# A change to a kernel

A Trainium2 kernel in Tile for eight cores. Each change is traced through the code before it is run; then its result is given, and at the end why.

## The inputs

From the reference program:

~~~python
kernel_name = 'mk_adaln_d1_jaxref_r8_79fd5a'
_drawn_inputs = setup_float32
def setup_float32(seed: int=0):
    np.random.seed(seed)
    _w = jnp.asarray
    def _L0_attn_setup():
        import jax, jax.numpy as jnp
        import numpy as np
        B, S, E = (2, 256, 128)
        H, W_SIZE = (16, 128)
        D = E // H
        key = jax.random.key(0)
        ks = jax.random.split(key, 7)
        std = 1.0 / np.sqrt(E)
        return {'x': jax.random.normal(ks[0], (B, S, E), dtype=jnp.float32), 'Wq': jax.random.normal(ks[1], (E, E), dtype=jnp.float32) * std, 'bq': jax.random.normal(ks[2], (E,), dtype=jnp.float32) * std, 'Wk': jax.random.normal(ks[3], (E, E), dtype=jnp.float32) * std, 'bk': jax.random.normal(ks[4], (E,), dtype=jnp.float32) * std, 'Wv': jax.random.normal(ks[5], (E, E), dtype=jnp.float32) * std, 'bv': jax.random.normal(ks[6], (E,), dtype=jnp.float32) * std}
    _L0_attn_in = _L0_attn_setup()
    def _L0_ffn_setup():
        import jax, jax.numpy as jnp
        import numpy as np
        D_MODEL = 128
        N_EXPERTS = 8
        TOP_K = 2
        FFN_HIDDEN = 4 * D_MODEL
        key = jax.random.key(0)
        ks = jax.random.split(key, 6)
        def xavier(k, shape):
            fan_in, fan_out = (shape[-2], shape[-1])
            lim = jnp.sqrt(6.0 / (fan_in + fan_out))
            return jax.random.uniform(k, shape, jnp.float32, -lim, lim)
        x = jax.random.normal(ks[0], (4, 256, D_MODEL), jnp.float32)
        w_gate = xavier(ks[1], (N_EXPERTS, D_MODEL))
        W1 = xavier(ks[2], (N_EXPERTS, D_MODEL, FFN_HIDDEN))
        b1 = jnp.zeros((N_EXPERTS, FFN_HIDDEN), jnp.float32)
        W2 = xavier(ks[3], (N_EXPERTS, FFN_HIDDEN, D_MODEL))
        b2 = jnp.zeros((N_EXPERTS, D_MODEL), jnp.float32)
        return {'x': x, 'w_gate': w_gate, 'W1': W1, 'b1': b1, 'W2': W2, 'b2': b2}
    _L0_ffn_in = _L0_ffn_setup()
    _L0_c = _w((lambda *s: np.random.randn(*s).astype(np.float32) * 0.05)(32, 128))
    _L0_wmod = _w((lambda *s: np.random.randn(*s).astype(np.float32) * 0.05)(128, 6 * 128) * 128 ** (-0.5))
    _d = {'L0_attn_x': _L0_attn_in['x'], 'L0_attn_Wq': _L0_attn_in['Wq'], 'L0_attn_bq': _L0_attn_in['bq'], 'L0_attn_Wk': _L0_attn_in['Wk'], 'L0_attn_bk': _L0_attn_in['bk'], 'L0_attn_Wv': _L0_attn_in['Wv'], 'L0_attn_bv': _L0_attn_in['bv'], 'L0_ffn_w_gate': _L0_ffn_in['w_gate'], 'L0_ffn_W1': _L0_ffn_in['W1'], 'L0_ffn_b1': _L0_ffn_in['b1'], 'L0_ffn_W2': _L0_ffn_in['W2'], 'L0_ffn_b2': _L0_ffn_in['b2'], 'L0_c': _L0_c, 'L0_wmod': _L0_wmod}
    _x0 = _d['L0_attn_x']
    _d['L0_attn_x'] = jax.random.normal(jax.random.fold_in(jax.random.key(0), 1), (32, 256, 128), dtype=_x0.dtype)
    del _x0
    return _d
def setup_float32(seed=0):
    import zlib
    import numpy as np
    out = dict(_drawn_inputs(seed))
    spreads = {'L0_ffn_b1': (0.0, 0.764), 'L0_ffn_b2': (0.0, 0.611)}
    factors = {'L0_attn_bq': 8.0, 'L0_attn_bk': 8.0, 'L0_attn_bv': 8.0}
    for name, (base, spread) in spreads.items():
        noise = np.random.default_rng([zlib.crc32(name.encode()), seed]).standard_normal(out[name].shape)
        drawn = base * np.exp(spread * noise) if base else spread * noise
        out[name] = jnp.asarray(drawn.astype(out[name].dtype))
    for name, factor in factors.items():
        out[name] = (out[name] * factor).astype(out[name].dtype)
    return out
def setup_inputs():
    return {k: jnp.asarray(v).astype(jnp.bfloat16) for k, v in setup_float32(0).items()}
~~~

## The kernel

This version passes the check below.

~~~python
import concourse.bass as bass
from concourse import mybir
from concourse.bass import MemoryType
F32 = mybir.dt.float32
BF16 = mybir.dt.bfloat16
I32 = mybir.dt.int32
ALU = mybir.AluOpType
ACTF = mybir.ActivationFunctionType
ENG = mybir.EngineType
AXX = mybir.AxisListType.X
NB = 4
S = 256
E = 128
H = 16
D = 8
NX = 8
HC = 4
SCALE = float(D) ** -0.5
LIMIT = 128
def input_shard_spec():
    shard = ("core_a", "core_b", "hbm")
    return {"L0_attn_x": (shard, None, None), "L0_c": (shard, None)}
def kernel(tc, ins, outs):
    nc = tc.nc
    x, out = ins["L0_attn_x"], outs[0]
    with (
        tc.sbuf_pool(name="const", bufs=1) as cp,
        tc.sbuf_pool(name="work", bufs=2) as wp,
        tc.sbuf_pool(name="probs", bufs=7) as pp,
        tc.sbuf_pool(name="gel", bufs=10) as gp,
        tc.psum_pool(name="ps_s", bufs=3) as ps_s,
        tc.psum_pool(name="ps_o", bufs=1) as ps_o,
        tc.psum_pool(name="ps_t", bufs=1) as ps_t,
    ):
        xn = cp.tile([128, 2, NB, E], BF16, name="xn")
        xr = cp.tile([128, NB, 2, E], BF16, name="xr")
        c_sb = cp.tile([NB, E], BF16, name="c_sb")
        wq_sb = cp.tile([128, 3, E], BF16, name="wq_sb")
        wmod_sb = cp.tile([128, 6, E], BF16, name="wmod_sb")
        w1_sb = cp.tile([128, NX, 512], BF16, name="w1_sb")
        w2_sb = cp.tile([128, NX * HC, E], BF16, name="w2_sb")
        b1_sb = cp.tile([NX * HC, 128], BF16, name="b1_sb")
        b2_sb = cp.tile([NX, E], BF16, name="b2_sb")
        wg_sb = cp.tile([NX, E], BF16, name="wg_sb")
        b16 = cp.tile([16, 3, D], BF16, name="b16")
        xv = x.rearrange("b (i p) e -> i p b e", p=128)
        nc.sync.dma_start(out=xn[:, 0], in_=xv[0])
        nc.scalar.dma_start(out=c_sb[:], in_=ins["L0_c"][:, :])
        nc.scalar.dma_start(out=wmod_sb[:], in_=ins["L0_wmod"].rearrange("k (n e) -> k n e", n=6))
        for i, n in ((1, "k"), (0, "q"), (2, "v")):
            nc.sync.dma_start(out=b16[:, i, :], in_=ins["L0_attn_b" + n].rearrange("(g d) -> g d", d=D))
            nc.sync.dma_start(out=wq_sb[:, i, :], in_=ins["L0_attn_W" + n][:, :])
        nc.sync.dma_start(out=xn[:, 1], in_=xv[1])
        nc.sync.dma_start(out=xr[:], in_=x.rearrange("b (p r) e -> p b r e", r=2))
        nc.sync.dma_start(out=wg_sb[:], in_=ins["L0_ffn_w_gate"][:, :])
        nc.sync.dma_start(out=b1_sb[:], in_=ins["L0_ffn_b1"].rearrange("e (h p) -> (e h) p", p=128))
        nc.sync.dma_start(out=b2_sb[:], in_=ins["L0_ffn_b2"][:, :])
        nc.sync.dma_start(out=w1_sb[:], in_=ins["L0_ffn_W1"].rearrange("e d h -> d e h"))
        nc.sync.dma_start(out=w2_sb[:], in_=ins["L0_ffn_W2"].rearrange("e (h p) d -> p (e h) d", p=128))
        ident = cp.tile([128, 128], BF16, name="ident")
        nc.gpsimd.memset(ident[:], 0.0)
        nc.gpsimd.affine_select(out=ident[:], in_=ident[:], pattern=[[-1, 128]], compare_op=ALU.not_equal, fill=1.0, base=0, channel_multiplier=1)
        warm = cp.tile([128, 512], BF16, name="warm")
        nc.vector.memset(warm[:], 0.0)
        scr = cp.tile([128, 1], F32, name="scr")
        nc.scalar.activation(scr[:], warm[:, 0:1], ACTF.Exp)
        wpad = cp.tile([128, 3, 16, 32], BF16, name="wpad")
        nc.vector.memset(wpad[:], 0.0)
        bpad = cp.tile([16, 3, 4, 32], BF16, name="bpad")
        nc.vector.memset(bpad[:], 0.0)
        e16 = cp.tile([16, 16, 64], BF16, name="e16")
        nc.vector.memset(e16[:], 0.0)
        nc.gpsimd.affine_select(out=e16[:], in_=e16[:], pattern=[[-1, 16], [0, 64]], compare_op=ALU.not_equal, fill=1.0, base=0, channel_multiplier=1)
        half8 = cp.tile([128, 8], F32, name="half8")
        nc.vector.memset(half8[:], -0.5)
        ones1 = cp.tile([128, 1], BF16, name="ones1")
        nc.vector.memset(ones1[:], 1.0)
        vT = cp.tile([128, S, H], BF16, name="vT")
        qT = cp.tile([128, S, H], BF16, name="qT")
        kT = cp.tile([128, S, H], BF16, name="kT")
        v_sb = cp.tile([128, NB, H, 2, 9], BF16, name="v_sb")
        m01 = cp.tile([128, 2, S], F32, name="m01")
        ms = tc.manual_schedule(engines={ENG.PE, ENG.Activation, ENG.DVE, ENG.Pool})
        ms.__enter__()
        in_s = [True]
        def tps(dtype=F32, shape=(128, 512), name="t"):
            if in_s[0]:
                return ps_s.tile(list(shape), dtype, name=name, tag="s")
            return ps_t.tile(list(shape), dtype, name=name, tag="t")
        def dummy(n, ap):
            for _ in range(n):
                nc.tensor.matmul(ap, warm[:, 0:128], warm[:], start=True, stop=True)
        warm_ps = ps_o.tile([128, 512], F32, name="warm_ps", tag="o")
        dummy(5, warm_ps[:])
        pc = tps(BF16, (128, 8), name="p_c")
        nc.tensor.transpose(pc[:, 0:NB], c_sb[:], ident[0:NB, 0:NB])
        th_ = cp.tile([128, NB], F32, name="th_")
        nc.scalar.activation(th_[:], pc[:, 0:NB], ACTF.Tanh, scale=0.5)
        silu2 = cp.tile([128, NB], BF16, name="silu2")
        def stats2(srcs, tag):
            n = len(srcs)
            st = wp.tile([128, n, 6], F32, name="st", tag="st" + tag)
            mv = wp.tile([128, n, 2], F32, name="mv", tag="mv" + tag)
            rs = wp.tile([128, n], F32, name="rs", tag="rs" + tag)
            for i, s in enumerate(srcs):
                nc.vector.bn_stats(st[:, i, :], s)
            for i in range(n):
                nc.vector.bn_aggr(mv[:, i, :], st[:, i, :])
            nc.vector.tensor_scalar(rs[:], mv[:, :, 1], 1e-5, None, ALU.add)
            return mv, rs
        def rsqrt(rs):
            n = rs.shape[1]
            nc.gpsimd.tensor_tensor(rs[:], rs[:], half8[:, 0:n], ALU.pow)
        def weight_T(i):
            p = tps(BF16, (128, 128), name="p_w")
            nc.tensor.transpose(p[:], wq_sb[:, i, :], ident[:])
            return p
        pk = weight_T(1)
        nc.scalar.copy(wpad[:, 1, :, 0:D], pk[:].rearrange("p (g d) -> p g d", d=D))
        pq = weight_T(0)
        nc.scalar.copy(wpad[:, 0, :, 0:D], pq[:].rearrange("p (g d) -> p g d", d=D))
        dummy(2, warm_ps[:])
        ln0 = []
        for k in range(2):
            ln0.append(stats2([xn[:, 0, b, :] for b in (2 * k, 2 * k + 1)], "a%d" % k))
            rsqrt(ln0[k][1])
            if k == 0:
                nc.vector.scalar_tensor_tensor(silu2[:], th_[:], 1.0, pc[:, 0:NB], ALU.add, ALU.mult)
        pm = tps(F32, (128, 6, NB), name="pm")
        for n in range(6):
            nc.tensor.matmul(pm[:, n, :], wmod_sb[:, n, :], silu2[:], start=True, stop=True)
        dummy(2, warm_ps[:])
        mod = cp.tile([128, 6, NB], F32, name="mod")
        bsp = cp.tile([128, 3, 16], F32, name="bsp")
        def bias_pad(i):
            nc.vector.tensor_copy(bpad[:, i, :, 0:D], b16[:, i, :][:, None, :].to_broadcast([16, 4, D]))
        def bias_setup():
            pbs = tps(F32, (128, 3, 16), name="p_bs")
            for i in (0, 1, 2):
                nc.tensor.matmul(pbs[:, i, :], bpad[:, i].rearrange("g c d -> g (c d)"), ident[0:16, 0:16], start=True, stop=True)
            nc.vector.tensor_copy(bsp[:], pbs[:])
        def late_consts():
            nc.gpsimd.memset(v_sb[:, :, :, :, 8:9], 1.0)
            nc.gpsimd.memset(m01[:], 1.0)
            nc.gpsimd.affine_select(out=m01[:], in_=m01[:], pattern=[[-1, 2], [1, S]], compare_op=ALU.is_ge, fill=0.0, base=128, channel_multiplier=-2)
            nc.gpsimd.affine_select(out=m01[:], in_=m01[:], pattern=[[1, 2], [-1, S]], compare_op=ALU.is_gt, fill=0.0, base=128, channel_multiplier=2)
        hT = cp.tile([128, NB, S], BF16, name="hT")
        def ln1_z(th, k, mv, rs):
            z = wp.tile([128, 2, E], BF16, name="z1", tag="z1%d" % k)
            for i in range(2):
                nc.vector.tensor_scalar(z[:, i, :], xn[:, th, 2 * k + i, :], mv[:, i, 0:1], rs[:, i : i + 1], ALU.subtract, ALU.mult)
            return z
        def ln1_T(z):
            p = tps(BF16, (128, 2, 128), name="p_z")
            for i in range(2):
                nc.tensor.transpose(p[:, i, :], z[:, i, :], ident[:])
            return p
        def ln1_evac(th, k, p, act):
            for i in range(2):
                b = 2 * k + i
                dst = hT[:, b, th * 128 : th * 128 + 128]
                if act:
                    nc.scalar.activation(dst, p[:, i, :], ACTF.Identity, scale=mod[:, 1, b : b + 1], bias=mod[:, 0, b : b + 1])
                else:
                    nc.vector.tensor_scalar(dst, p[:, i, :], mod[:, 1, b : b + 1], mod[:, 0, b : b + 1], ALU.mult, ALU.add)
        bias_pad(1)
        z0 = ln1_z(0, 0, *ln0[0])
        nc.vector.tensor_scalar(mod[:], pm[:], 0.5, None, ALU.mult)
        nc.vector.tensor_scalar(mod[:, 1::3, :], mod[:, 1::3, :], 1.0, None, ALU.add)
        bias_pad(0)
        bias_pad(2)
        z1 = ln1_z(0, 1, *ln0[1])
        in_s[0] = False
        pk0 = [ps_t.tile([128, 8, 64], F32, name="p_k0", tag="t"), ps_o.tile([128, 8, 64], F32, name="p_k1", tag="o")]
        in_s[0] = True
        QKV = (qT, kT, vT)
        def spread_mm(p, i, tq, gh, first):
            for gi in range(8):
                for c in range(NB):
                    nc.tensor.matmul(p[32 * c : 32 * c + 32, gi, :], wpad[:, i, gh * 8 + gi, :], hT[:, c, tq * 64 : tq * 64 + 64], start=first, stop=first or gi == 7)
        def bias_mm(p, i, gh):
            for c in range(NB):
                nc.tensor.matmul(p[32 * c : 32 * c + 32].rearrange("p g t -> p (g t)"), bpad[:, i, c, :], e16[:, gh * 8 : gh * 8 + 8, :].rearrange("p g t -> p (g t)"), start=True, stop=False)
        def spread_out(p, i, tq, gh, eng):
            dst = QKV[i][:, tq * 64 : tq * 64 + 64, gh * 8 : gh * 8 + 8].rearrange("p t g -> p g t")
            if eng == "a":
                nc.scalar.copy(dst, p)
            else:
                nc.vector.tensor_tensor(dst, p, bsp[:, i, gh * 8 : gh * 8 + 8][:, :, None].to_broadcast([128, 8, 64]), ALU.add)
        def spread(i, tq, gh, eng="v"):
            p = tps(F32, (128, 8, 64), name="p_sp")
            if eng == "a":
                bias_mm(p, i, gh)
            spread_mm(p, i, tq, gh, eng != "a")
            spread_out(p[:], i, tq, gh, eng)
        def v_heads(tq):
            pv = tps(F32, (128, 256), name="p_v")
            for k in range(8):
                h, jb = tq * 4 + k // 2, k % 2
                nc.tensor.matmul(
                    pv[:, k * 32 : (k + 1) * 32],
                    vT[:, h * 16 + jb * 8 : h * 16 + jb * 8 + 8, :].rearrange("p t g -> p (t g)"),
                    ident[:].rearrange("p (c x) -> p c x", c=4)[:, :, 0:8],
                    start=True, stop=True,
                )
            nc.vector.tensor_copy(
                v_sb[:, :, tq * 4 : tq * 4 + 4, :, 0:8].rearrange("p c h j d -> p c (h j) d"),
                pv[:].rearrange("p (k c d) -> p c k d", c=4, d=8),
            )
        at = cp.tile([128, NB, 2, E], F32, name="at")
        recs = cp.tile([128, 4, 32], F32, name="recs")
        x1 = cp.tile([128, NB, 2, E], F32, name="x1")
        h2T = cp.tile([128, NB, S], BF16, name="h2T")
        cw = cp.tile([128, NB, 2, NX], F32, name="cw")
        gates = cp.tile([128, 2, NB, E], F32, name="gates")
        qv = qT[:].rearrange("p t g -> p (t g)")
        kv = kT[:].rearrange("p t g -> p (t g)")
        one_reg = nc.gpsimd.to_reg(1.0)
        units = [(pr, 0, h) for h in range(8) for pr in range(2)] + [(pr, 1, h) for pr in range(2) for h in range(8, 16)]
        st_ps, st_P, st_o, st_post = {}, {}, {}, []
        def emit_qk(us, warmer=0):
            for u in us:
                st_ps[u] = ps_s.tile([128, 2, 2, S], F32, name="s_ps", tag="s")
            if warmer:
                nc.tensor.matmul(st_ps[us[0]][:].rearrange("p a b c -> p (a b c)")[:, 0:warmer], warm[:, 0:128], warm[:, 0:warmer], start=True, stop=True)
            for jb in range(2):
                for u in us:
                    pr, th, h = units[u]
                    for ci in range(2):
                        c = pr * 2 + ci
                        nc.tensor.matmul(
                            st_ps[u][:, ci, jb, :],
                            kv[32 * c : 32 * c + 32, h * 256 + jb * 128 : h * 256 + jb * 128 + 128],
                            qv[32 * c : 32 * c + 32, h * 256 : h * 256 + 256],
                            start=True, stop=True,
                        )
        def emit_exp(u):
            P = pp.tile([128, 2, 2, S], BF16, name="P")
            st_P[u] = P
            nc.scalar.activation(P[:], st_ps.pop(u)[:], ACTF.Exp, scale=SCALE)
            nc.gpsimd.affine_select(out=P[:, :, 0, 128:256], in_=P[:, :, 0, 128:256], pattern=[[0, 2], [-1, 128]], compare_op=ALU.is_ge, fill=one_reg, base=0, channel_multiplier=1)
            nc.gpsimd.affine_select(out=P[:, :, 1, 0:128], in_=P[:, :, 1, 0:128], pattern=[[0, 2], [1, 128]], compare_op=ALU.is_gt, fill=one_reg, base=0, channel_multiplier=-1)
        def group_of(u):
            pr, th, h = units[u]
            return h // 4 if th == 0 else 2 + pr
        def emit_pv(u):
            pr, th, h = units[u]
            g = group_of(u)
            if u == 0 or group_of(u - 1) != g:
                o = ps_o.tile([128, 288], F32, name="o_ps", tag="o")
                st_o[g] = o[:].rearrange("p (x h d) -> p x h d", x=8 if th == 0 else 4, d=9)
            o = st_o[g]
            hh = h % 4 if th == 0 else h % 8
            P = st_P.pop(u)
            Pv = P[:].rearrange("p c j (i r) -> p c j r i", r=2)
            for ci in range(2):
                for r in range(2):
                    x = 4 * (pr if th == 0 else 0) + 2 * ci + r
                    for jb in range(2):
                        nc.tensor.matmul(o[:, x, hh, :], Pv[:, ci, jb, r, :], v_sb[:, pr * 2 + ci, h, jb, :], start=(jb == 0), stop=(jb == 1))
            if u + 1 == len(units) or group_of(u + 1) != g:
                n, nh = (8, 4) if th == 0 else (4, 8)
                rec = recs[:, g].rearrange("p (x h) -> p x h", x=n)
                nc.vector.reciprocal(rec, o[:, :, :, 8])
                cols = slice(g * 32, g * 32 + 32) if th == 0 else slice(64, 128)
                bs = slice(0, 4) if th == 0 else slice(2 * pr, 2 * pr + 2)
                nc.vector.tensor_tensor(
                    at[:, bs, :, cols].rearrange("p c r (h d) -> p (c r) h d", d=D),
                    o[:, :, :, 0:8], rec[:, :, :, None].to_broadcast([128, n, nh, D]), ALU.mult)
                residual(bs, cols)
        def residual(bs, cols):
            n, nb = cols.stop - cols.start, bs.stop - bs.start
            nc.vector.tensor_tensor(x1[:, bs, :, cols], at[:, bs, :, cols], gates[:, 0, bs, cols][:, :, None, :].to_broadcast([128, nb, 2, n]), ALU.mult)
            nc.vector.tensor_tensor(x1[:, bs, :, cols], x1[:, bs, :, cols], xr[:, bs, :, cols], ALU.add)
        def guard(dst):
            rv = recs[:].rearrange("p g x -> p (g x)")
            g1 = wp.tile([128, 128], F32, name="g1_")
            nc.vector.tensor_scalar(g1[:], rv, 1e-30, None, ALU.is_ge)
            g2 = wp.tile([128, 128], F32, name="g2_")
            nc.vector.scalar_tensor_tensor(g2[:], rv, 1e20, g1[:], ALU.is_le, ALU.mult)
            nc.vector.tensor_reduce(dst, g2[:], AXX, ALU.min)
        def safe_attention():
            with tc.For_i(0, H, 1) as h:
                qs = wp.tile([128, S], BF16, name="qs")
                nc.vector.tensor_copy(qs[:], qv[:, bass.ds(h * 256, 256)])
                ks = wp.tile([128, S], BF16, name="ks")
                nc.vector.tensor_copy(ks[:], kv[:, bass.ds(h * 256, 256)])
                vs = wp.tile([128, NB, 1, 2, 9], BF16, name="vs")
                nc.vector.tensor_copy(vs[:], v_sb[:, :, bass.ds(h, 1), :, :])
                for c in range(NB):
                    s = tps(F32, (128, 2, S), name="f_s")
                    for r in range(2):
                        nc.tensor.matmul(s[:, r, :], qs[32 * c : 32 * c + D, r::2], ks[32 * c : 32 * c + D, :], start=True, stop=True)
                    sm = wp.tile([128, 2, S], F32, name="f_sm")
                    nc.vector.tensor_tensor(sm[:], s[:], m01[:], ALU.mult)
                    nm = wp.tile([128, 2], F32, name="f_nm")
                    nc.vector.reduce_max(nm[:], sm[:], axis=AXX)
                    nc.vector.tensor_scalar(nm[:], nm[:], -SCALE, None, ALU.mult)
                    Pf = wp.tile([128, 2, S], BF16, name="f_P")
                    for r in range(2):
                        nc.scalar.activation(Pf[:, r, :], sm[:, r, :], ACTF.Exp, bias=nm[:, r : r + 1], scale=SCALE)
                    pt = tps(BF16, (128, 2, 2, 128), name="f_pt")
                    for r in range(2):
                        for jb in range(2):
                            nc.tensor.transpose(pt[:, r, jb, :], Pf[:, r, jb * 128 : jb * 128 + 128], ident[:])
                    PT = wp.tile([128, 2, 2, 128], BF16, name="f_PT")
                    nc.vector.tensor_copy(PT[:], pt[:])
                    po = tps(F32, (128, 2, 16), name="f_o")
                    for r in range(2):
                        for jb in range(2):
                            nc.tensor.matmul(po[:, r, 0:9], PT[:, r, jb, :], vs[:, c, 0, jb, :], start=(jb == 0), stop=(jb == 1))
                    fr = wp.tile([128, 2, 1], F32, name="f_r")
                    nc.vector.reciprocal(fr[:], po[:, :, 8:9])
                    nc.vector.tensor_tensor(at[:, c, :, bass.ds(h * 8, 8)], po[:, :, 0:8], fr[:].to_broadcast([128, 2, D]), ALU.mult)
        def post(pr):
            cs = (2 * pr, 2 * pr + 1)
            tiles = [(c, r) for c in cs for r in range(2)]
            mv, rs = stats2([x1[:, c, r, :] for c, r in tiles], "b")
            yield
            rsqrt(rs)
            yield
            z = wp.tile([128, 4, E], BF16, name="z2", tag="z2")
            for i, (c, r) in enumerate(tiles):
                nc.vector.tensor_scalar(z[:, i, :], x1[:, c, r, :], mv[:, i, 0:1], rs[:, i : i + 1], ALU.subtract, ALU.mult)
            yield
            p = tps(BF16, (128, 4, 128), name="p_z2")
            for i in range(4):
                nc.tensor.transpose(p[:, i, :], z[:, i, :], ident[:])
            for i, c in enumerate(cs):
                nc.vector.tensor_scalar(h2T[:, c, :], p[:, 2 * i : 2 * i + 2].rearrange("p a b -> p (a b)"), mod[:, 4, c : c + 1], mod[:, 3, c : c + 1], ALU.mult, ALU.add)
            yield
            pl = tps(F32, (128, 4, NX), name="p_l")
            for i, (c, r) in enumerate(tiles):
                nc.tensor.matmul(pl[:, i, :], h2T[:, c, r * 128 : (r + 1) * 128], wgT[:], start=True, stop=True)
            lg = wp.tile([128, 4, NX], F32, name="lg")
            nc.vector.tensor_copy(lg[:], pl[:])
            m8 = wp.tile([128, 4, 8], F32, name="m8")
            for i in range(4):
                nc.vector.max(m8[:, i, :], lg[:, i, :])
            sh4 = [128, 4, NX]
            df = wp.tile(sh4, F32, name="df")
            nc.vector.tensor_tensor(df[:], lg[:], m8[:, :, 0:1].to_broadcast(sh4), ALU.subtract)
            sel = wp.tile(sh4, F32, name="sel")
            nc.vector.tensor_tensor(sel[:], lg[:], m8[:, :, 1:2].to_broadcast(sh4), ALU.is_ge)
            yield
            tt = wp.tile(sh4, F32, name="tt")
            nc.scalar.activation(tt[:], df[:], ACTF.Tanh, scale=0.5)
            yield
            den = wp.tile(sh4, F32, name="den")
            nc.vector.tensor_scalar(den[:], tt[:], -1.0, 1.0, ALU.mult, ALU.add)
            nc.vector.reciprocal(den[:], den[:])
            ex = wp.tile(sh4, F32, name="ex")
            nc.vector.scalar_tensor_tensor(ex[:], tt[:], 1.0, den[:], ALU.add, ALU.mult)
            sm = wp.tile([128, 4, 1], F32, name="sm")
            nc.vector.reduce_sum(sm[:], ex[:], axis=AXX)
            nc.vector.reciprocal(sm[:], sm[:])
            nc.vector.tensor_tensor(ex[:], ex[:], sel[:], ALU.mult)
            nc.vector.tensor_tensor(cw[:, cs[0] : cs[1] + 1].rearrange("p a r e -> p (a r) e"), ex[:], sm[:].to_broadcast(sh4), ALU.mult)
            yield
        smal = cp.tile([128, 64], F32, name="smal")
        wgT = cp.tile([128, NX], BF16, name="wgT")
        b1T = smal[:, 0:32]
        def small_T():
            p = tps(BF16, (128, 64), name="p_sm")
            nc.tensor.transpose(p[:, 0:32], b1_sb[:], ident[0:32, 0:32])
            nc.tensor.transpose(p[:, 32:40], wg_sb[:], ident[0:NX, 0:NX])
            nc.vector.tensor_copy(smal[:, 0:40], p[:, 0:40])
            nc.vector.tensor_copy(wgT[:], smal[:, 32:40])
        def gate_rows():
            g2 = mod[:, 2::3, :]
            sg = cp.tile([128, 2, NB], F32, name="g_sg")
            nc.vector.tensor_scalar(sg[:], g2, 0.0, 0.5, ALU.is_ge, ALU.subtract)
            ab = cp.tile([128, 2, NB], F32, name="g_ab")
            nc.vector.tensor_tensor(ab[:], g2, sg[:], ALU.mult)
            gc = cp.tile([128, 2, NB], F32, name="g_c")
            nc.vector.tensor_scalar(ab[:], ab[:], 4.0, 0.5, ALU.mult, ALU.max)
            nc.vector.tensor_tensor(gc[:], ab[:], sg[:], ALU.mult)
            hi = cp.tile([128, 2, NB], BF16, name="g_hi")
            nc.vector.tensor_copy(hi[:], gc[:])
            lo = cp.tile([128, 2, NB], BF16, name="g_lo")
            nc.vector.tensor_tensor(lo[:], gc[:], hi[:], ALU.subtract)
            yield
            for i in range(2):
                for hb in range(2):
                    p = tps(F32, (128, 2, 128), name="p_gt")
                    for b in range(2):
                        for k, part in enumerate((hi, lo)):
                            nc.tensor.matmul(p[:, b, :], part[:, i, 2 * hb + b : 2 * hb + b + 1].to_broadcast([128, 128]), ident[:], start=(k == 0), stop=(k == 1))
                    nc.vector.tensor_copy(gates[:, i, 2 * hb : 2 * hb + 2], p[:])
                    yield
        vdone = set()
        def vh(tq):
            v_heads(tq)
            vdone.add(tq)
        def ln_th1():
            stats = [stats2([xn[:, 1, b, :] for b in (2 * k, 2 * k + 1)], "a%d" % k) for k in range(2)]
            yield
            for _, rs in stats:
                rsqrt(rs)
            yield
            zs = [ln1_z(1, k, *stats[k]) for k in range(2)]
            yield
            for k in range(2):
                ln1_evac(1, k, ln1_T(zs[k]), False)
            yield
        def pair(i, tq):
            def f():
                for gh in range(2):
                    spread(i, tq, gh)
            return f
        l1, gr = ln_th1(), gate_rows()
        bg = {
            0: [lambda: vh(0), lambda: spread(0, 1, 0)],
            1: [],
            2: [lambda: spread(0, 1, 1), lambda: next(l1)],
            3: [lambda: next(l1)],
            4: [lambda: spread(2, 1, 0), lambda: next(gr)],
            5: [lambda: next(l1)],
            6: [lambda: spread(2, 1, 1), lambda: next(gr)],
            7: [lambda: next(l1)],
            8: [lambda: vh(1), lambda: next(gr)],
            9: [lambda: spread(1, 2, 0)],
            10: [lambda: spread(1, 2, 1)],
            11: [lambda: spread(0, 2, 0)],
            12: [lambda: spread(0, 2, 1)],
            13: [lambda: spread(1, 3, 0)],
            14: [lambda: spread(1, 3, 1)],
            15: [lambda: spread(0, 3, 0)],
            16: [lambda: spread(0, 3, 1)],
            17: [lambda: spread(2, 2, 0)],
            18: [lambda: spread(2, 2, 1)],
            19: [lambda: vh(2), lambda: spread(2, 3, 0)],
            20: [lambda: spread(2, 3, 1)],
            21: [small_T],
            22: [lambda: vh(3)],
            23: [lambda: next(gr)],
            24: [lambda: next(gr)],
        }
        NC0 = 4 * E + 2
        obs = [cp.tile([128, NC0 if hf == 0 else 4 * E], BF16, name="ob%d" % hf) for hf in range(2)]
        everys = [cp.tile([128, 8, NC0 if hf == 0 else 4 * E], BF16, name="every%d" % hf) for hf in range(2)]
        nc.gpsimd.memset(obs[0][:, 4 * E : NC0], 1.0)
        accs, pys, gs_of, phs = {}, {}, {}, {}
        def ffn_bias(half):
            cwb = wp.tile([128, 4, NX], BF16, name="cwb")
            nc.vector.tensor_copy(cwb[:], cw[:, 2 * half : 2 * half + 2].rearrange("p a r e -> p (a r) e"))
            pcw = tps(BF16, (128, 512), name="p_cw")
            for t in range(4):
                nc.tensor.transpose(pcw[0:NX, t * 128 : (t + 1) * 128], cwb[:, t, :], ident[:])
            cwT = wp.tile([NX, 512], BF16, name="cwT")
            nc.vector.tensor_copy(cwT[:], pcw[0:NX, :])
            yield
            pb = tps(F32, (128, 4, E), name="p_b")
            for t in range(4):
                nc.tensor.matmul(pb[:, t, :], cwT[:, t * 128 : (t + 1) * 128], b2_sb[:], start=True, stop=True)
            nc.vector.tensor_tensor(accs[half][:], accs[half][:], pb[:], ALU.add)
            yield
        def g1(half, e, hp):
            rhs = h2T[:, 2 * half : 2 * half + 2, :].rearrange("p a b -> p (a b)")
            ph = ps_s.tile([128, 2, 512], F32, name="p_h", tag="s")
            phs[(half, e, hp)] = ph
            for k in range(2):
                hc = hp * 2 + k
                nc.tensor.matmul(ph[:, k, :], w1_sb[:, e, hc * 128 : (hc + 1) * 128], rhs, start=True, stop=True)
        def gelu(half, e, hp):
            ph = phs.pop((half, e, hp))
            for k in range(2):
                hc = hp * 2 + k
                g = gp.tile([128, 512], BF16, name="g")
                nc.scalar.activation(g[:], ph[:, k, :], ACTF.Gelu, bias=b1T[:, e * HC + hc : e * HC + hc + 1])
                gs_of.setdefault((half, e), []).append(g)
        def g2(half, e, part):
            pool, tag = ((ps_o, "o"), (ps_t, "t"))[part]
            py, gs = pool.tile([128, 2, E], F32, name="p_y", tag=tag), gs_of[(half, e)]
            if e == 0 and part == 0:
                accs[half] = wp.tile([128, 4, E], F32, name="acc")
            acc = accs[half]
            for t in (2 * part, 2 * part + 1):
                for hc in range(HC):
                    nc.tensor.matmul(py[:, t % 2, :], gs[hc][:, t * 128 : (t + 1) * 128], w2_sb[:, e * HC + hc, :], start=(hc == 0), stop=(hc == HC - 1))
            for t in (2 * part, 2 * part + 1):
                wcol = cw[:, 2 * half + t // 2, t % 2, e : e + 1]
                if e == 0:
                    nc.vector.tensor_scalar(acc[:, t, :], py[:, t % 2, :], wcol, None, ALU.mult)
                else:
                    nc.vector.scalar_tensor_tensor(acc[:, t, :], py[:, t % 2, :], wcol, acc[:, t, :], ALU.mult, ALU.add)
        def finish_half(half):
            acc = accs[half]
            for bi in range(2):
                av = acc[:, 2 * bi : 2 * bi + 2, :]
                nc.vector.tensor_tensor(av, av, gates[:, 1, half * 2 + bi, :][:, None, :].to_broadcast([128, 2, E]), ALU.mult)
                nc.vector.tensor_tensor(obs[half][:, bi * 256 : bi * 256 + 256].rearrange("p (r e) -> p r e", r=2), av, x1[:, half * 2 + bi], ALU.add)
        ov = out.rearrange("(k h b) (p r) e -> h p k b r e", k=8, h=2, r=2)
        def gather(half):
            ev, iv = everys[half][:], obs[half][:]
            with tc.collective(replica_groups=[list(range(8))], shared_outs=[ev], sems=1) as cc:
                (recv,) = cc.sems
                cc.remote_dma_broadcast_einops(ev, iv, remote_sem=recv, repeat="R p f -> S p R f")
                cc.wait_inc(recv, 16, acquire=[ev])
            for b in range(2):
                nc.sync.dma_start(out=ov[half][:, :, b].rearrange("p k r e -> p k (r e)"), in_=everys[half][:, :, b * 256 : b * 256 + 256])
        bias_mm(pk0[0], 1, 0)
        bias_mm(pk0[1], 1, 1)
        pz = ln1_T(z0)
        ln1_evac(0, 0, pz, True)
        pz = ln1_T(z1)
        ln1_evac(0, 1, pz, False)
        bias_setup()
        for gh in range(2):
            spread_mm(pk0[gh], 1, 0, gh, False)
            spread_out(pk0[gh][:], 1, 0, gh, "a")
            pq0 = ps_s.tile([128, 8, 64], F32, name="p_q0", tag="s")
            spread_mm(pq0, 0, 0, gh, True)
            spread_out(pq0[:], 0, 0, gh, "v")
        late_consts()
        pvw = weight_T(2)
        nc.scalar.copy(wpad[:, 2, :, 0:D], pvw[:].rearrange("p (g d) -> p g d", d=D))
        in_s[0] = False
        spread(1, 1, 0, "a")
        emit_qk((0, 1))
        spread(2, 0, 0)
        spread(2, 0, 1)
        spread(1, 1, 1, "a")
        NU = len(units)
        pvn = 0
        def pv_upto(lim):
            nonlocal pvn
            while pvn <= lim and units[pvn][2] // 4 in vdone:
                emit_pv(pvn)
                pvn += 1
        for u in range(NU):
            emit_exp(u)
            if u < 15:
                if u % 2 == 1:
                    emit_qk((u + 1, u + 2))
            elif u == 15:
                emit_qk((16,))
                emit_qk((17,))
            elif u + 2 < NU:
                emit_qk((u + 2,), 256 if u >= 28 else 0)
            if u < 17:
                if u % 2 == 1:
                    pv_upto(u - 2)
            elif u == 24:
                pv_upto(23)
            else:
                pv_upto(u - 2)
            for f in bg.get(u, ()):
                f()
            if u >= 26:
                if not st_post:
                    st_post.append(post(0))
                next(st_post[0], None)
        while pvn < NU:
            emit_pv(pvn)
            pvn += 1
        in_s[0] = True
        guard(obs[0][:, 4 * E : 4 * E + 1])
        b0, b1, post1 = ffn_bias(0), ffn_bias(1), post(1)
        halfsteps = [(half, e, hp) for half in range(2) for e in range(NX) for hp in range(2)]
        g1(*halfsteps[0])
        pend = []
        for k, (half, e, hp) in enumerate(halfsteps):
            gelu(half, e, hp)
            if k + 1 < len(halfsteps):
                g1(*halfsteps[k + 1])
            if k < 3:
                next(st_post[0], None)
            if k >= 2:
                ph, pe, _ = halfsteps[k - 2]
                g2(ph, pe, hp)
                if pe == NX - 1 and hp == 1:
                    finish_half(ph)
                    gather(ph)
            if 3 <= k:
                next(b0, None)
            if 3 <= k:
                next(post1, None)
            if 20 <= k:
                next(b1, None)
            if k == 30:
                ok8 = wp.tile([128, 1], BF16, name="ok8")
                nc.vector.tensor_reduce(ok8[:], everys[0][:, :, 4 * E], AXX, ALU.min)
                pg = tps(F32, (128, 8), name="p_g")
                nc.tensor.matmul(pg[0:1, 0:1], ok8[:], ones1[:], start=True, stop=True)
                fl = wp.tile([1, 1], I32, name="fl")
                nc.vector.tensor_copy(fl[:], pg[0:1, 0:1])
        g2(1, NX - 1, 0)
        g2(1, NX - 1, 1)
        finish_half(1)
        ms.__exit__(None, None, None)
        gather(1)
        good = nc.values_load(fl[:], min_val=0, max_val=128)
        with tc.If(good < LIMIT):
            safe_attention()
            for pr in range(2):
                residual(slice(2 * pr, 2 * pr + 2), slice(0, E))
                for _ in post(pr):
                    pass
            for half in range(2):
                for e in range(NX):
                    gs_of.pop((half, e), None)
                    for hp in range(2):
                        g1(half, e, hp)
                        gelu(half, e, hp)
                    for part in range(2):
                        g2(half, e, part)
                for _ in ffn_bias(half):
                    pass
                finish_half(half)
                gather(half)
~~~

## The check

Each version is built for the chip and then run in the instruction-level simulator with its race detector on. The run must end, and the outputs must be finite and agree with the reference within bounds. A version can fail by a data race, a semaphore race, a deadlock, NaN or inf, wrong values, a read of memory that it has not written, or a refusal by the build. The simulator fills memory that was never written with NaN and refuses most reads of bytes that still belong to an earlier tile. Tile gives a tile its slot at its first write; tiles of one tag take their slots in the order in which the code first writes them, while other ready work may be reordered; a deadlock over slots is found when the kernel is built.

## Change 1, to the kernel above

~~~diff
--- before.py
+++ after.py
@@ -115,11 +115,12 @@
             p = tps(BF16, (128, 128), name="p_w")
             nc.tensor.transpose(p[:], wq_sb[:, i, :], ident[:])
             return p
+        dummy(1, warm_ps[:])
         pk = weight_T(1)
         nc.scalar.copy(wpad[:, 1, :, 0:D], pk[:].rearrange("p (g d) -> p g d", d=D))
         pq = weight_T(0)
         nc.scalar.copy(wpad[:, 0, :, 0:D], pq[:].rearrange("p (g d) -> p g d", d=D))
-        dummy(2, warm_ps[:])
+        dummy(3, warm_ps[:])
         ln0 = []
         for k in range(2):
             ln0.append(stats2([xn[:, 0, b, :] for b in (2 * k, 2 * k + 1)], "a%d" % k))
@@ -129,7 +130,7 @@
         pm = tps(F32, (128, 6, NB), name="pm")
         for n in range(6):
             nc.tensor.matmul(pm[:, n, :], wmod_sb[:, n, :], silu2[:], start=True, stop=True)
-        dummy(2, warm_ps[:])
+        dummy(1, warm_ps[:])
         mod = cp.tile([128, 6, NB], F32, name="mod")
         bsp = cp.tile([128, 3, 16], F32, name="bsp")
         def bias_pad(i):
@@ -171,6 +172,8 @@
         bias_pad(2)
         z1 = ln1_z(0, 1, *ln0[1])
         in_s[0] = False
+        warm_alt = tps(name="warm_alt")
+        dummy(2, warm_alt[:])
         pk0 = [ps_t.tile([128, 8, 64], F32, name="p_k0", tag="t"), ps_o.tile([128, 8, 64], F32, name="p_k1", tag="o")]
         in_s[0] = True
         QKV = (qT, kT, vT)
@@ -410,29 +413,29 @@
             return f
         l1, gr = ln_th1(), gate_rows()
         bg = {
-            0: [lambda: vh(0), lambda: spread(0, 1, 0)],
-            1: [],
-            2: [lambda: spread(0, 1, 1), lambda: next(l1)],
+            0: [lambda: spread(2, 0, 1), lambda: next(l1)],
+            1: [lambda: vh(0), lambda: next(l1)],
+            2: [lambda: next(l1), lambda: spread(0, 1, 0)],
             3: [lambda: next(l1)],
-            4: [lambda: spread(2, 1, 0), lambda: next(gr)],
-            5: [lambda: next(l1)],
-            6: [lambda: spread(2, 1, 1), lambda: next(gr)],
-            7: [lambda: next(l1)],
-            8: [lambda: vh(1), lambda: next(gr)],
-            9: [lambda: spread(1, 2, 0)],
-            10: [lambda: spread(1, 2, 1)],
-            11: [lambda: spread(0, 2, 0)],
-            12: [lambda: spread(0, 2, 1)],
-            13: [lambda: spread(1, 3, 0)],
-            14: [lambda: spread(1, 3, 1)],
-            15: [lambda: spread(0, 3, 0)],
-            16: [lambda: spread(0, 3, 1)],
-            17: [lambda: spread(2, 2, 0)],
-            18: [lambda: spread(2, 2, 1)],
-            19: [lambda: vh(2), lambda: spread(2, 3, 0)],
+            4: [lambda: spread(0, 1, 1)],
+            5: [lambda: spread(2, 1, 0), lambda: next(gr)],
+            6: [lambda: spread(2, 1, 1)],
+            7: [lambda: vh(1), lambda: next(gr)],
+            8: [lambda: next(gr), lambda: spread(1, 2, 0)],
+            9: [lambda: spread(1, 2, 1)],
+            10: [lambda: spread(0, 2, 0)],
+            11: [lambda: spread(0, 2, 1)],
+            12: [lambda: spread(1, 3, 0)],
+            13: [lambda: spread(1, 3, 1)],
+            14: [lambda: spread(0, 3, 0)],
+            15: [lambda: spread(0, 3, 1)],
+            16: [lambda: spread(2, 2, 0)],
+            17: [lambda: spread(2, 2, 1)],
+            18: [lambda: vh(2)],
+            19: [lambda: spread(2, 3, 0)],
             20: [lambda: spread(2, 3, 1)],
-            21: [small_T],
-            22: [lambda: vh(3)],
+            21: [lambda: vh(3)],
+            22: [small_T],
             23: [lambda: next(gr)],
             24: [lambda: next(gr)],
         }
@@ -499,28 +502,32 @@
                 cc.wait_inc(recv, 16, acquire=[ev])
             for b in range(2):
                 nc.sync.dma_start(out=ov[half][:, :, b].rearrange("p k r e -> p k (r e)"), in_=everys[half][:, :, b * 256 : b * 256 + 256])
-        bias_mm(pk0[0], 1, 0)
-        bias_mm(pk0[1], 1, 1)
+        for gh in range(2):
+            bias_mm(pk0[gh], 1, gh)
         pz = ln1_T(z0)
+        dummy(1, warm_alt[:])
         ln1_evac(0, 0, pz, True)
         pz = ln1_T(z1)
+        dummy(2, warm_alt[:])
         ln1_evac(0, 1, pz, False)
         bias_setup()
+        pvw = weight_T(2)
+        nc.scalar.copy(wpad[:, 2, :, 0:D], pvw[:].rearrange("p (g d) -> p g d", d=D))
         for gh in range(2):
             spread_mm(pk0[gh], 1, 0, gh, False)
             spread_out(pk0[gh][:], 1, 0, gh, "a")
             pq0 = ps_s.tile([128, 8, 64], F32, name="p_q0", tag="s")
             spread_mm(pq0, 0, 0, gh, True)
             spread_out(pq0[:], 0, 0, gh, "v")
+        spread(2, 0, 0)
         late_consts()
-        pvw = weight_T(2)
-        nc.scalar.copy(wpad[:, 2, :, 0:D], pvw[:].rearrange("p (g d) -> p g d", d=D))
         in_s[0] = False
         spread(1, 1, 0, "a")
         emit_qk((0, 1))
-        spread(2, 0, 0)
-        spread(2, 0, 1)
-        spread(1, 1, 1, "a")
+        pk1 = ps_o.tile([128, 8, 64], F32, name="p_k1", tag="o")
+        bias_mm(pk1, 1, 1)
+        spread_mm(pk1, 1, 1, 1, False)
+        spread_out(pk1[:], 1, 1, 1, "a")
         NU = len(units)
         pvn = 0
         def pv_upto(lim):
@@ -532,12 +539,12 @@
             emit_exp(u)
             if u < 15:
                 if u % 2 == 1:
-                    emit_qk((u + 1, u + 2))
+                    emit_qk((u + 1, u + 2), 512)
             elif u == 15:
                 emit_qk((16,))
                 emit_qk((17,))
             elif u + 2 < NU:
-                emit_qk((u + 2,), 256 if u >= 28 else 0)
+                emit_qk((u + 2,), 512)
             if u < 17:
                 if u % 2 == 1:
                     pv_upto(u - 2)
~~~

### Trace

**Step 1. Hunks in order.**
(a) One `dummy(1, warm_ps[:])` is added before `weight_T(1)`, and the following dummy grows from 2 to 3. These are PE writes to the ps_o bank.
(b) The dummy after `pm` shrinks from 2 to 1.
(c) `warm_alt = tps(name="warm_alt")` is added while `in_s[0]` is False, with `dummy(2, warm_alt[:])`. It uses pool ps_t, tag "t".
(d) The `bg` table is reordered. It touches v_sb, qT, kT, hT and gates.
(e) The startup block turns `bias_mm` into a loop, adds `dummy(1, warm_alt[:])` and `dummy(2, warm_alt[:])`, moves `pvw` up, moves `spread(2, 0, 0)` up, and moves `spread(2, 0, 1)` into `bg`.
(f) `pk1` in ps_o, tag "o", replaces `spread(1, 1, 1, "a")`.
(g) `emit_qk` gets a 512-column warmer.

**Step 2. Hunks (a) and (b): is warm_ps still safe?** warm_ps sits in ps_o with bufs=1, and its last access is `dummy(1, warm_ps[:])` after `pm`. The next tile of tag "o" is `pk0[1]`, first written by `bias_mm(pk0[1], 1, 1)`, later in the code. The release of warm_ps therefore depends only on earlier PE work. `warm` is set by a DVE memset before any of these matmuls. Nothing goes wrong here.

**Step 3. Hunk (c): which slot does warm_alt take?** With `in_s[0] = False`, `tps` returns `ps_t.tile([128, 512], F32, ..., tag="t")`, which is 2 KiB and one bank. PSUM use is ps_s 3 × 4 KiB = 6 banks, ps_o 1 and ps_t 1, so all 8 banks are used and tag "t" has exactly one slot. `dummy(2, warm_alt[:])` is its first write, so warm_alt takes that slot. No earlier tile used tag "t", because `in_s[0]` was True until here.

The next line creates `pk0[0]` as `ps_t.tile([128, 8, 64], F32, name="p_k0", tag="t")`, with the same pool and tag. The tile() call takes nothing; the slot comes at the first write.

**Step 4. When is pk0[0] first written, against the last use of warm_alt?** The PE stream as written after hunk (c) is:
1. `dummy(2, warm_alt[:])`: 2 matmuls into warm_alt.
2. `bias_mm(pk0[0], 1, 0)` from the loop with gh=0: 4 matmuls, c=0..3, and the first write of pk0[0].
3. `bias_mm(pk0[1], 1, 1)`, gh=1.
4. `ln1_T(z0)`: 2 transposes.
5. `dummy(1, warm_alt[:])`.
6. `ln1_T(z1)`: 2 transposes.
7. `dummy(2, warm_alt[:])`.

Item 2 needs the only slot of tag "t". That slot is freed when warm_alt is released, and a release depends on every accessor of the tile. The accessors are the matmuls of items 1, 5 and 7. So item 2 waits for items 5 and 7.

**Step 5. Could items 5 and 7 run before item 2?** They read only `warm` and write warm_alt, so their data do not depend on pk0. However, the region is opened with `tc.manual_schedule(engines={ENG.PE, ENG.Activation, ENG.DVE, ENG.Pool})`, and PE is in the set, so the PE order is the written one. The printed lines do not show its body. Its name and the hand-interleaved warm-up matmuls point to written order.

In that order item 5 sits behind item 2 on PE, and item 2 waits for the release that needs item 5. The Trainium skill says that TensorE matmuls start and complete in program order and that only LDWEIGHTS is pulled ahead. The hardware queue would therefore not break the loop either. The cycle is bias_mm(pk0[0]) → release(warm_alt) → dummy(1, warm_alt) → bias_mm(pk0[0]). It is a cycle over a slot, which the build finds.

**Step 6. Could the two tiles merely overlap instead?** That would need pk0[0] to get the bank while warm_alt is live. With one slot, the allocator does not hand it out before the release. A silent overwrite of the bias is thus excluded, and the wait is what remains.

**Step 7. Hunk (d): do producers still precede consumers?** v, first block: `spread(2, 0, 0)` runs at startup, `spread(2, 0, 1)` at u=0 and `vh(0)` at u=1, after both. The first pv is at u=3, so v_sb is ready.

`l1` is advanced at u=0, 1, 2, 3, its four stages. hT's second half is complete before `spread(1, 2, 0)` at u=8.

Units 8 and 9 (h=4) are emitted at u=7. They need q of tq 1, written at u=2 and u=4, and k of tq 1, written at startup. Unit 16 (h=8) is emitted at u=15; q and k of tq 2 finish at u=11. Unit 20 (h=12) is emitted at u=18; tq 3 finishes at u=15.

`vh(1)` at u=7 follows u=5 and u=6, `vh(2)` at u=18 follows u=16 and u=17, and `vh(3)` at u=21 follows u=19 and u=20.

`gr` is advanced at u=5, 7 and 8, so `gates[:, 0]` is full at u=8. Group 0 closes with unit 7 in `pv_upto(7)` at u=9. `small_T` at u=22 precedes `post` from u=26. The table holds.

**Step 8. Rest of (e).** `pvw` writes `wpad[:, 2]` on ScalarE before `spread(2, 0, 0)` reads it, and `bsp` is written in `bias_setup` before that. `spread(2, 0, 0)` takes an "s" slot, and each such tile is read out before a later one needs it.

**Step 9. Hunks (f) and (g).** `pk1` takes tag "o" after `pk0[1]` has been evacuated by `spread_out(..., "a")`. The first o_ps comes later, so there is no loop over "o". `bias_mm` opens with start=True and `spread_mm` follows with start=False, as `spread` did.

The warmer writes columns 0:512 of a 1024-column tile, exactly one bank. The real matmuls then start with start=True and overwrite every column, so no warmer value survives.

**Step 10. Weighing.** One fault stands: warm_alt and pk0[0] share the single "t" slot with interleaved lifetimes on an ordered engine. It is met at scheduling, before any simulation. Nothing else found competes with it. The remaining doubt is whether the scheduler could hoist the dummies ahead of `bias_mm`, which the manual schedule makes unlikely. The forecast is a deadlock found by the build.

Verdict before the run: it deadlocks (chance of passing: 5 in 100).

### Result

The version deadlocked.

~~~text
concourse.bass_interp.DeadlockException: Deadlock detected!
Tile p_k0_236 (needed by I-253, InstMatmult from kernel.py::186) is waiting for a slot of tag 't' of pool 'ps_t' (bufs=1); all of that tag's slots are held by warm_alt_233.
If the tiles on a line above must be live at the same time, raise bufs= for their tag or give some of them another tag.
Core 0, ins I-254, InstMatmult from kernel.py::186 deadlocked waiting for instruction I-253, InstMatmult from kernel.py::186 to start in instruction I-254
Core 0, ins I-255, InstMatmult from kernel.py::186 deadlocked waiting for instruction I-253, InstMatmult from kernel.py::186 to start in instruction I-255
Core 0, ins I-259, InstMatmult from kernel.py::186 deadlocked waiting for instruction I-258, InstMatmult from kernels/tile_own_9
~~~

## Trying a fix

Steps 4 and 5 hold: I-253 is the first `bias_mm` matmul into `p_k0_236`, and `warm_alt_233` holds the sole "t" slot for dummies behind it. The biases must follow the last dummy; ps_o is also promised to `pk0[1]`. The last message line is cut.

~~~diff
--- before.py
+++ after.py
@@ -503,6 +503,4 @@
             for b in range(2):
                 nc.sync.dma_start(out=ov[half][:, :, b].rearrange("p k r e -> p k (r e)"), in_=everys[half][:, :, b * 256 : b * 256 + 256])
-        for gh in range(2):
-            bias_mm(pk0[gh], 1, gh)
         pz = ln1_T(z0)
         dummy(1, warm_alt[:])
@@ -510,4 +508,6 @@
         pz = ln1_T(z1)
         dummy(2, warm_alt[:])
+        for gh in range(2):
+            bias_mm(pk0[gh], 1, gh)
         ln1_evac(0, 1, pz, False)
         bias_setup()
~~~

All five warm_alt matmuls now precede the first write of `pk0[0]` on PE, so its slot is free by then. Both biases still precede `spread_mm(pk0[gh], 1, 0, gh, False)`, which adds onto them. No tile or bank is added. The risk left is a second fault in the reordered `bg` table or in `pk1`, hidden by the failed build; recounting the slots and producers there finds none. Chance of passing: 91 in 100.

The patched version passed the check.

The run confirms that the cycle over tag "t" is gone; the patched version was not run on a chip. The patch cures the fault and keeps every dummy. It gives up the place of the biases ahead of the `ln1_T` transposes. "The biases must follow the last dummy" is too wide: it holds in this layout for `pk0[0]` alone, and `bias_mm(pk0[1], 1, 1)`, on tag "o", could have stayed.

## Why change 1 failed

The rule comes from the code and the notes on slots: pool `ps_t` has `bufs=1`, a tile takes its slot at its first write, and it keeps the slot until its last access. On an engine held to its written order, the next tile's first write therefore has to stand behind that last access.

Before the change these lines were protected because nothing used tag "t" ahead of `pk0[0]`.

On a chip. The build stops while the instructions are being ordered, so no program exists and nothing reaches a chip.

The trace in hindsight. Steps 3 to 5 decided it and hold: the tag resolved through `in_s[0]`, the PE items listed in order, and the cycle closed through the release of warm_alt.

Step 5 rested on the unprinted body of `tc.manual_schedule`, and step 10 kept the hoisting of the dummies as a doubt. The deadlock bears out the reading that PE keeps the written order. The readings in steps 7 to 9 of the `bg` table, `pk1` and the 512-column warmer fit the pass of the patched version, which leaves those lines alone; no run tested any of them by itself.

To carry over. When a tile is added in a manually scheduled region, resolve its pool and tag under the flag in force. Then check that its last access precedes the first write of the next tile wherever that tag has one slot. Where the tag has more slots, one of the tiles that hold them must have had its last access before a further tile is first written.
